# A change to a kernel

A Trainium2 kernel in raw Bass. Each change is traced through the code before it is run; then its result is given, and at the end why.

## The inputs

The reference program's inputs, by name, type and shape:

~~~text
x: float32 [2, 2048, 512]
itok_B_0_15: int32 [2]
itok_B_0_7: int32 [2]
L0_cond_down_W: float32 [128, 512]
L0_cond_down_b: float32 [128]
L0_cond_up_W: float32 [512, 128]
L0_cond_up_b: float32 [512]
L0_cond_expert_W: float32 [16, 128, 128]
L0_cond_expert_b: float32 [16, 128]
L0_cond_domain_emb: float32 [16, 128]
L0_cond_ln_gamma: float32 [512]
L0_cond_ln_beta: float32 [512]
L1_cond_Wi: float32 [8, 512, 2048]
L1_cond_bi: float32 [8, 2048]
L1_cond_Wo: float32 [8, 2048, 512]
L1_cond_bo: float32 [8, 512]
L1_cond_gamma: float32 [8, 512]
L1_cond_beta: float32 [8, 512]
~~~

## The kernel

This version passes the check below. Parts that the changes do not touch are left out, as marked.

~~~python
from contextlib import ExitStack
import concourse.bass as bass
from concourse import mybir
ALU = mybir.AluOpType
ACT = mybir.ActivationFunctionType
F32 = mybir.dt.float32
F32R = mybir.dt.float32r
I32 = mybir.dt.int32
P = 128
BATCH, SEQ, D = 2, 2048, 512
A = 128
FF = 2048
E0, E1 = 16, 8
EPS0, EPS1 = 1e-5, 1e-12
TOK = 512
SUB = TOK // P
KD = D // P
CH = FF // P
BLK = 32
TILES = BATCH * SEQ // TOK
PER_BATCH = SEQ // TOK
WI_AHEAD, WO_AHEAD = 4, 2
WI_RING, WO_RING, H_RING = 4, 4, 4
UP_AT, NORM_AT, TURN_AT, SPLIT_AT = (4, 6, 8, 10), (5, 7, 9, 11), (6, 8, 10, 12), (7, 9, 11, 13)
WARM = (11, 1, 7, 8)
EARLY = 4
LATE = 4
def adapter_ffn(nc, xT_d, x_d, ids_d, down_d, upW_d, exp_d, vec0_d, w_d, bi_d, vec1_d, out_d):
    with ExitStack() as ctx:
        def sb(name, shape, dt=F32):
            return ctx.enter_context(nc.sbuf_tensor(name, shape, dt))
        def sem(name):
            return ctx.enter_context(nc.semaphore(name))
# ... lines 34 to 37 left out
        rows = sb("rows", [P, 2, SUB, D])
        h = sb("h", [P, H_RING, 2, TOK], F32R)
        xt_raw = sb("xt_raw", [P, KD, TOK])
# ... lines 41 to 43 left out
        up_w = sb("up_w", [P, 2, D], F32R)
        exp_w = sb("exp_w", [P, 2, A], F32R)
# ... lines 46 to 48 left out
        down_raw = sb("down_raw", [P, D + 1])
        up_raw = rows[:, 1, 0, :]
        exp_raw = sb("exp_raw", [P, BATCH, A + 2])
        exp_off = down_raw[:, 0:A]
        ident = sb("ident", [P, P])
        up_b = sb("up_b", [P, BATCH, D])
        vec0 = sb("vec0", [P, 2, D])
        g0, be0 = vec0[:, 0, :], vec0[:, 1, :]
        vec1 = sb("vec1", [P, BATCH, 3, D])
        bi = sb("bi", [P, BATCH, CH])
        hid_b = sb("hid_b", [P, 1])
        ids_all = sb("ids_all", [P, BATCH], I32)
        valid = sb("valid", [P, 3, BATCH])
        ids = sb("ids", [1, 4, BATCH], I32)
        idx = sb("idx", [1, 2, BATCH], I32)
# ... lines 64 to 66 left out
        stats = [sb(f"stats{i}", [P, SUB, 6]) for i in range(2)]
        mv = [sb(f"mv{i}", [P, SUB, 2]) for i in range(2)]
        var = [sb(f"var{i}", [P, SUB]) for i in range(2)]
        rstd = [sb(f"rstd{i}", [P, SUB]) for i in range(2)]
        ps_h = ctx.enter_context(nc.psum_tensor("ps_h", [P, 2, TOK], F32))
        acc = ctx.enter_context(nc.psum_tensor("acc", [P, SUB, D], F32))
        ps0 = ctx.enter_context(nc.psum_tensor("ps0", [P, 2, TOK], F32))
        def xt_part(u, k):
            return x1t[1][:, :, k, :] if isinstance(u, int) and u == 0 else xt[:, k % 2, :, :]
        def hidden_bank(t, c):
            return acc[:, c - 2, :] if isinstance(t, int) and t == 0 and c in (2, 3) else ps_h[:, c % 2, :]
        ids_landed = sem("ids_landed")
        ids_all_landed = sem("ids_all_landed")
        down_landed, up_landed, up_b_landed = sem("down_landed"), sem("up_landed"), sem("up_b_landed")
        exp_landed = [sem(f"exp_landed{b}") for b in range(BATCH)]
        vec0_landed = sem("vec0_landed")
        ffn_landed = [sem(f"ffn_landed{b}") for b in range(BATCH)]
        xt_first = [sem(f"xt_first{k}") for k in range(KD)]
        xt_landed = sem("xt_landed")
        rows_landed = [sem(f"rows_landed{s}") for s in range(SUB)]
# ... lines 87 to 90 left out
        const_ready = sem("const_ready")
        down_w_hi, down_w_ready = sem("down_w_hi"), sem("down_w_ready")
        up_w_hi, up_w_ready = sem("up_w_hi"), sem("up_w_ready")
        exp_w_ready, exp_b_ready = sem("exp_w_ready"), sem("exp_b_ready")
        fold_done, fold_hi, fold_split = sem("fold_done"), sem("fold_hi"), sem("fold_split")
        bias_done, up_b_ready = sem("bias_done"), sem("up_b_ready")
# ... lines 97 to 100 left out
        sum_ready = [sem("sum0_ready"), sem("sum1_ready")]
# ... lines 102 to 107 left out
        xb_ready = sem("xb_ready")
        stats_ready = [sem("stats0_ready"), sem("stats1_ready")]
# ... lines 110 to 117 left out
        x1_ready, y_ready = sem("x1_ready"), sem("y_ready")
        x1t_hi, x1t_split = sem("x1t_hi"), sem("x1t_split")
        res_ready = sem("res_ready")
        def wait(eng, s, value):
            if not isinstance(value, int) or value > 0:
                eng.wait_ge(s, value)
        def ahead(t, bt, bu, c):
            return (t, bt, c) if c < CH else (t + 1, bu, c - CH)
        def for_tiles(eng, tile):
            tile(0, 0, 0, 0)
            with eng.Fori(0, (TILES - 2) // 2) as i:
                tile(2 * i + 1, 1, i // 2, (i + 1) // 2)
                tile(2 * i + 2, 0, (i + 1) // 2, (i + 1) // 2)
            tile(TILES - 1, (TILES - 1) % 2, BATCH - 1, None)
        block = ctx.enter_context(nc.Block())
        @block.sync
        def _(sp):
            sp.dma_start(ids[:, 0:2, :], ids_d.rearrange("p (i b) -> p i b", b=BATCH)).then_inc(ids_landed, 16)
            sp.dma_start(down_raw[:, :], down_d).then_inc(down_landed, 16)
            for k in range(KD):
                sp.dma_start(xt_raw[:, k, :], xT_d[0, :, k, :]).then_inc(xt_first[k], 16)
                if k == 0:
                    sp.dma_start(ids_all[:, :], ids_d[:, 0:BATCH].to_broadcast([P, BATCH])).then_inc(ids_all_landed, 16)
            sp.dma_start(up_raw, upW_d).then_inc(up_landed, 16)
            sp.dma_start(up_b[:, 1:2, :], vec0_d[:, 0:1, :].to_broadcast([P, 1, D])).then_inc(up_b_landed, 16)
            sp.wait_ge(idx_ready, 2)
            e0 = [sp.value_load(idx[0:1, 0, b:b + 1], min_val=0, max_val=E0 - 1) for b in range(BATCH)]
            e1 = [sp.value_load(idx[0:1, 1, b:b + 1], min_val=0, max_val=E1 - 1) for b in range(BATCH)]
            def load_w(b, c):
                sp.dma_start(w_raw[:, c, :, :], w_d[e1[b], c, :, :, :]).then_inc(w_landed[c], 16)
            def load_ffn(b):
                sp.dma_start(bi[:, b, :], bi_d[e1[b], :, :]).then_inc(ffn_landed[b], 16)
                sp.dma_start(vec1[:, b, :, :], vec1_d[e1[b], :, :, :].to_broadcast([P, 3, D])).then_inc(ffn_landed[b], 16)
            sp.dma_start(exp_raw[:, 0, :], exp_d[e0[0], :, :]).then_inc(exp_landed[0], 16)
            for s in range(SUB):
                sp.dma_start(rows[:, 0, s, :], x_d[0, s, :, :]).then_inc(rows_landed[s], 16)
            sp.dma_start(vec0[:, :, :], vec0_d[:, 1:3, :].to_broadcast([P, 2, D])).then_inc(vec0_landed, 16)
            load_w(0, 0)
            load_w(0, 1)
            load_ffn(0)
            load_w(0, 2)
            load_w(0, 3)
            sp.dma_start(exp_raw[:, 1, :], exp_d[e0[1], :, :]).then_inc(exp_landed[1], 16)
            sp.wait_ge(xt_split, KD)
            sp.dma_start(xt_raw[:, :, :], xT_d[1, :, :, :]).then_inc(xt_landed, 16)
            for c in range(4, CH):
                load_w(0, c)
            for s in range(SUB):
                sp.wait_ge(xb_ready, s + 1)
                sp.dma_start(rows[:, 1, s, :], x_d[1, s, :, :]).then_inc(rows_landed[s], 16)
            load_ffn(1)
            def load_xt(u):
                sp.wait_ge(xt_split, KD * u)
                sp.dma_start(xt_raw[:, :, :], xT_d[u, :, :, :]).then_inc(xt_landed, 16)
            def store_y(t, s, parity):
                if t < TILES - 1:
                    sp.wait_ge(y_ready, SUB * t + s + 1)
                elif s < SUB - 1:
                    sp.wait_ge(y_added, s + 1)
                else:
                    sp.wait_ge(y_ready, SUB * t + 1)
                sp.dma_start(out_d[t, s, :, :], rows[:, parity, s, :]).then_inc(y_stored[s], 16)
            def load_rows(u, s, parity):
                sp.wait_ge(y_stored[s], 16 * (u - 1))
                sp.dma_start(rows[:, parity, s, :], x_d[u, s, :, :]).then_inc(rows_landed[s], 16)
            def turn(t, parity, xt_too):
                if xt_too:
                    load_xt(t + 2)
                store_y(t - 1, 0, 1 - parity)
                for s in range(1, SUB):
                    store_y(t - 1, s, 1 - parity)
                    load_rows(t + 1, s - 1, 1 - parity)
                load_rows(t + 1, SUB - 1, 1 - parity)
# ... lines 191 to 205 left out
        def _(pool):
            pool.memset(ident[:, :], 0.0).then_inc(const_ready, 1)
            pool.memset(neghalf[:, :], -0.5).then_inc(const_ready, 1)
            pool.wait_ge(const_ready, 2)
            pool.affine_select(out=ident[:, :], in_=ident[:, :], compare_op=ALU.not_equal, fill=1.0, base=0,
                               pattern=[[-1, P]], channel_multiplier=1).then_inc(const_ready, 1)
            def wi_rest(t, c):
                pool.wait_ge(wi_hi, CH * t + c + 1)
                slot = wi[:, c % WI_RING, :, :, :]
                pool.tensor_tensor(slot[:, 1], w_raw[:, c, 0, :].rearrange("p (k i) -> p k i", k=KD),
                                   slot[:, 0].bitcast(F32), ALU.subtract).then_inc(wi_lo, 1)
            def wo_rest(t, c):
                pool.wait_ge(wo_hi, CH * t + c + 1)
                slot = wo[:, c % WO_RING, :, :]
                pool.tensor_tensor(slot[:, 1], w_raw[:, c, 1, :], slot[:, 0].bitcast(F32),
                                   ALU.subtract).then_inc(wo_lo, 1)
            def inverse_root(blk, t, s):
                pool.wait_ge(var_ready[blk], SUB * t + s + 1)
                pool.tensor_tensor(rstd[blk][:, s:s + 1], var[blk][:, s:s + 1], neghalf[:, :],
                                   ALU.pow).then_inc(rstd_ready[blk], 1)
            def add_up_bias(u, bu, s, parity):
                pool.wait_ge(rows_landed[s], 16 * (u + 1))
                pool.sem_inc(rows_seen, 1)
                r = rows[:, parity, s, :]
                pool.tensor_tensor(r, r, up_b[:, bu, :], ALU.add).then_inc(xb_ready, 1)
            def add_out_bias(u, bu, s, parity):
                pool.wait_ge(turned, SUB * u + s + 1)
                pool.sem_inc(turned_seen, 1)
                r = rows[:, parity, s, :]
                pool.tensor_tensor(r, r, vec1[:, bu, 0, :], ALU.add).then_inc(res_ready, 1)
            def times_gamma(s):
                pool.wait_ge(act_centered, s + 1)
                r = rows[:, 1, s, :]
                pool.tensor_tensor(r, r, vec1[:, BATCH - 1, 1, :], ALU.mult).then_inc(times_gamma_done, 1)
            def add_beta(s, scaled, count):
                pool.wait_ge(scaled, count)
                r = rows[:, 1, s, :]
                pool.tensor_tensor(r, r, vec1[:, BATCH - 1, 2, :], ALU.add).then_inc(y_added, 1)
            pool.wait_ge(down_w_hi, 1)
            pool.tensor_tensor(down_w[:, 1, :, :], down_raw[:, 0:D].rearrange("p (k i) -> p k i", k=KD),
                               down_w[:, 0, :, :].bitcast(F32), ALU.subtract).then_inc(down_w_ready, 1)
            pool.wait_ge(up_w_hi, 1)
            pool.tensor_tensor(up_w[:, 1, :], up_raw, up_w[:, 0, :].bitcast(F32), ALU.subtract).then_inc(up_w_ready, 1)
            pool.wait_ge(up_b_landed, 16)
            for s in range(SUB):
                add_up_bias(0, 1, s, 0)
            inverse_root(0, 0, 0)
            inverse_root(0, 0, 1)
            wi_rest(0, 0)
            wi_rest(0, 1)
            wi_rest(0, 2)
            wi_rest(0, 3)
            inverse_root(0, 0, 2)
            inverse_root(0, 0, 3)
            wo_rest(0, 0)
            wo_rest(0, 1)
            pool.wait_ge(up_b_ready, 1)
            pool.wait_ge(ffn_landed[0], 32)
            for s in range(SUB):
                add_out_bias(0, 0, s, 0)
            def tile(t, parity, bt, bu):
                more = bu is not None
                for c in range(CH):
                    if more or c + WI_AHEAD < CH:
                        wi_rest(*ahead(t, bt, bu, c + WI_AHEAD)[::2])
                    if c in (1, 2, 3, 4) and not (isinstance(t, int) and t == 0):
                        inverse_root(1, t - 1, c - 1)
                    if more and c in NORM_AT:
                        inverse_root(0, t + 1, NORM_AT.index(c))
                    if more or c + WO_AHEAD < CH:
                        wo_rest(*ahead(t, bt, bu, c + WO_AHEAD)[::2])
                    if more and c in (3, 4, 5, 6):
                        add_up_bias(t + 1, bu, c - 3, 1 - parity)
                    if more and c in SPLIT_AT:
                        add_out_bias(t + 1, bu, SPLIT_AT.index(c), 1 - parity)
                    if isinstance(t, int) and t == 0 and c == CH - 1:
                        pool.wait_ge(up_b_ready, 2)
                        pool.wait_ge(ffn_landed[1], 32)
            for_tiles(pool, tile)
            t = TILES - 1
            inverse_root(1, t, 0)
# ... lines 287 to 293 left out
            add_beta(2, act_scaled, 2)
        @block.scalar
        def _(act):
            act.wait_ge(const_ready, 2)
            act.activation(warm[:, :], neghalf[:, :], ACT.Gelu)
            def xt_round(u, k):
                if isinstance(u, int) and u == 0:
                    act.wait_ge(xt_first[k], 16)
                else:
                    act.wait_ge(xt_landed, 16 * u)
                    act.wait_ge(down_done, KD * u + k - 1)
                act.activation(xt_part(u, k)[:, 0], xt_raw[:, k, :], ACT.Copy).then_inc(xt_hi, 1)
            def hidden(u):
                act.wait_ge(down_done, KD * (u + 1))
                act.activation(hid[:, 0, :], ps0[:, 0, :], ACT.Gelu, bias=down_raw[:, D:D + 1])
                act.activation(ps0[:, 0, :], ps0[:, 0, :], ACT.Gelu, bias=down_raw[:, D:D + 1]).then_inc(hid_hi, 1)
            def fold_round(b):
                act.wait_ge(fold_done, b + 1)
                act.activation(fold_w[:, b, 0, :], ps0[:, 1, :], ACT.Copy).then_inc(fold_hi, 1)
            def x1t_round(u, s, parity):
                act.wait_ge(turned, SUB * u + s + 1)
                act.activation(x1t[parity][:, 0, :, s * P:(s + 1) * P],
                               ps0[:, s % 2, :].rearrange("p (k i) -> p k i", k=KD), ACT.Copy).then_inc(x1t_hi, 1)
            def wi_round(t, bt, c):
                act.wait_ge(w_landed[c], 16 * (bt + 1))
                wait(act, mm1_done, CH * t + c - WI_RING + 1)
                act.activation(wi[:, c % WI_RING, 0, :, :],
                               w_raw[:, c, 0, :].rearrange("p (k i) -> p k i", k=KD), ACT.Copy).then_inc(wi_hi, 1)
            def wo_round(t, bt, c):
                act.wait_ge(w_landed[c], 16 * (bt + 1))
                wait(act, mm2_done, SUB * (CH * t + c - WO_RING + 1))
                act.activation(wo[:, c % WO_RING, 0, :], w_raw[:, c, 1, :], ACT.Copy).then_inc(wo_hi, 1)
# ... lines 326 to 352 left out
            def tile(t, parity, bt, bu):
                more = bu is not None
                for c in range(CH):
                    if more and c in SPLIT_AT:
                        x1t_round(t + 1, SPLIT_AT.index(c), 1 - parity)
                    if more and c in (0, 1):
                        xt_round(t + 1, 2 * c)
                        xt_round(t + 1, 2 * c + 1)
                    if more or c + WI_AHEAD < CH:
                        wi_round(*ahead(t, bt, bu, c + WI_AHEAD))
                    if more or c + WO_AHEAD < CH:
                        wo_round(*ahead(t, bt, bu, c + WO_AHEAD))
                    if isinstance(t, int) and t == 0 and c + 2 < EARLY:
                        pass
                    elif c + 2 < CH:
                        gelu(t, c + 2, parity)
                    elif more:
                        gelu(t + 1, c + 2 - CH, 1 - parity)
                    if more and c == 1:
                        hidden(t + 1)
                    if isinstance(t, int) and t == 0 and c == 3:
                        fold_round(1)
            for_tiles(act, tile)
            def center(s):
                act.wait_ge(negmean_ready, s + 1)
                r = rows[:, 1, s, :]
                act.activation(r, r, ACT.Identity, bias=negmean[:, s:s + 1]).then_inc(act_centered, 1)
            def scale(s, count):
                act.wait_ge(times_gamma_done, count)
                act.wait_ge(rstd_ready[1], SUB * (TILES - 1) + s + 1)
                r = rows[:, 1, s, :]
                act.activation(r, r, ACT.Identity, scale=rstd[1][:, s:s + 1]).then_inc(act_scaled, 1)
# ... lines 385 to 390 left out
        def _(dve):
            steps = [0]
            def step(ins):
                steps[0] += 1
                ins.then_inc(setup_step, 1)
                dve.wait_ge(setup_step, steps[0])
            dve.wait_ge(ids_landed, 16)
            dve.tensor_scalar(idx[:, 0, :], ids[:, 0, :], 0.0, float(E0 - 1), ALU.max, ALU.min).then_inc(idx_ready, 1)
            step(dve.tensor_scalar(ids[:, 2, :], ids[:, 1, :], 0.0, float(E1), ALU.is_lt, ALU.mult))
            step(dve.tensor_tensor(ids[:, 3, :], ids[:, 1, :], ids[:, 2, :], ALU.add))
            dve.tensor_scalar(idx[:, 1, :], ids[:, 3, :], 0.0, float(E1 - 1), ALU.max, ALU.min).then_inc(idx_ready, 1)
            def split(dst_hi, dst_lo, src):
                step(dve.tensor_copy(dst_hi, src))
                step(dve.tensor_tensor(dst_lo, src, dst_hi.bitcast(F32), ALU.subtract))
            def chunks(a, n=KD):
                return a.rearrange("p (k i) -> p k i", k=n)
            def xt_rest(u, k):
                dve.wait_ge(xt_hi, KD * u + k + 1)
                part = xt_part(u, k)
                dve.tensor_tensor(part[:, 1], xt_raw[:, k, :], part[:, 0].bitcast(F32),
                                  ALU.subtract).then_inc(xt_split, 1)
            def hid_rest(u):
                dve.wait_ge(hid_hi, u + 1)
                dve.tensor_tensor(hid[:, 1, :], ps0[:, 0, :], hid[:, 0, :].bitcast(F32),
                                  ALU.subtract).then_inc(hid_split, 1)
            def fold_rest(b):
                dve.wait_ge(fold_hi, b + 1)
                dve.tensor_tensor(fold_w[:, b, 1, :], ps0[:, 1, :], fold_w[:, b, 0, :].bitcast(F32),
                                  ALU.subtract).then_inc(fold_split, 1)
            def up_bias(b, bank):
                dve.wait_ge(bias_done, b + 1)
                dve.tensor_tensor(up_b[:, b, :], bank, up_b[:, 1, :], ALU.add).then_inc(up_b_ready, 1)
            def normalize(blk, t, subs, row, gamma, beta, eps, done):
                for s in subs:
                    dve.wait_ge(sum_ready[blk], SUB * t + s + 1)
                    dve.bn_stats(stats[blk][:, s, :], row(s)).then_inc(stats_ready[blk], 1)
                for s in subs:
                    dve.wait_ge(stats_ready[blk], SUB * t + s + 1)
                    dve.sem_inc(stats_seen[blk], 1)
                    dve.bn_aggr(mv[blk][:, s, :], stats[blk][:, s, :]).then_inc(mv_ready[blk], 1)
                for s in subs:
                    dve.wait_ge(mv_ready[blk], SUB * t + s + 1)
                    dve.tensor_scalar(var[blk][:, s:s + 1], mv[blk][:, s, 1:2], eps, None,
                                      ALU.add).then_inc(var_ready[blk], 1)
                for s in subs:
                    dve.scalar_tensor_tensor(out=row(s), in0=row(s), scalar=mv[blk][:, s, 0:1], in1=gamma,
                                             op0=ALU.subtract, op1=ALU.mult).then_inc(centered[blk], 1)
                for s in subs:
                    before = SUB - 1 if isinstance(t, int) and blk == 1 and t == TILES - 1 else 0
                    dve.wait_ge(centered[blk], SUB * t + s + 1 - before)
                    dve.wait_ge(rstd_ready[blk], SUB * t + s + 1)
                    dve.scalar_tensor_tensor(out=row(s), in0=row(s), scalar=rstd[blk][:, s:s + 1], in1=beta,
                                             op0=ALU.mult, op1=ALU.add).then_inc(done, 1)
            def adapter_sum(u, s, parity, bank):
                r = rows[:, parity, s, :]
                dve.wait_ge(up_done, SUB * u + s + 1)
                dve.wait_ge(xb_ready, SUB * u + s + 1)
                dve.tensor_tensor(r, bank, r, ALU.add).then_inc(sum_ready[0], 1)
            def adapter_rows(u, subs, parity):
                normalize(0, u, subs, lambda s: rows[:, parity, s, :], g0, be0, EPS0, x1_ready)
            def turn_blocks(u, s, parity):
                dve.wait_ge(x1_ready, SUB * u + s + 1)
                for q in range(P // BLK):
                    for g in range(P // BLK):
                        src = chunks(rows[q * BLK:(q + 1) * BLK, parity, s, :])[:, :, g * BLK:(g + 1) * BLK]
                        dst = chunks(ps0[g * BLK:(g + 1) * BLK, s % 2, :])[:, :, q * BLK:(q + 1) * BLK]
                        last = dve.transpose(dst, src)
                last.then_inc(turned, 1)
            def x1t_rest(u, s, parity):
                dve.wait_ge(x1t_hi, SUB * u + s + 1)
                part = x1t[parity][:, :, :, s * P:(s + 1) * P]
                dve.tensor_tensor(part[:, 1], chunks(ps0[:, s % 2, :]), part[:, 0].bitcast(F32),
                                  ALU.subtract).then_inc(x1t_split, 1)
            def h_rest(t, c):
                dve.wait_ge(gelu_done, CH * t + c + 1)
                dve.tensor_tensor(h[:, c % H_RING, 1, :], hidden_bank(t, c), h[:, c % H_RING, 0, :].bitcast(F32),
                                  ALU.subtract).then_inc(h_split, 1)
            def take_acc(t, s, parity):
                if isinstance(t, int) and t == TILES - 1:
# ... lines 470 to 473 left out
                r = rows[:, parity, s, :]
                dve.tensor_tensor(r, acc[:, s, :], r, ALU.add).then_inc(sum_ready[1], 1)
            def out_rows(t, bt, subs, parity):
                normalize(1, t, subs, lambda s: rows[:, parity, s, :], vec1[:, bt, 1, :], vec1[:, bt, 2, :],
                          EPS1, y_ready)
            def start_shared(t, s, parity):
                dve.wait_ge(sum_ready[1], SUB * t + s + 1)
                dve.bn_stats(stats[1][:, s, :], rows[:, parity, s, :]).then_inc(stats_ready[1], 1)
                dve.wait_ge(stats_ready[1], SUB * t + s + 1)
                dve.bn_aggr(mv[1][:, s, :], stats[1][:, s, :]).then_inc(mv_ready[1], 1)
                dve.wait_ge(mv_ready[1], SUB * t + s + 1)
                dve.tensor_scalar(negmean[:, s:s + 1], mv[1][:, s, 0:1], -1.0, None, ALU.mult).then_inc(negmean_ready, 1)
                dve.tensor_scalar(var[1][:, s:s + 1], mv[1][:, s, 1:2], EPS1, None, ALU.add).then_inc(var_ready[1], 1)
            def end_shared(t, s, parity):
                dve.wait_ge(act_centered, s + 1)
                dve.wait_ge(rstd_ready[1], SUB * t + s + 1)
                r = rows[:, parity, s, :]
                dve.scalar_tensor_tensor(out=r, in0=r, scalar=rstd[1][:, s:s + 1], in1=vec1[:, BATCH - 1, 1, :],
                                         op0=ALU.mult, op1=ALU.mult).then_inc(dve_scaled, 1)
            def expert_matrix(b):
                dve.wait_ge(down_w_ready, 1)
                step(dve.tensor_scalar(exp_off[:, :], ident[:, :], valid[:, 1, b:b + 1], None, ALU.mult))
                dve.wait_ge(exp_landed[b], 16)
                w = exp_raw[:, b, 0:A]
                step(dve.scalar_tensor_tensor(out=w, in0=w, scalar=valid[:, 0, b:b + 1], in1=exp_off[:, :],
                                              op0=ALU.mult, op1=ALU.add))
                step(dve.tensor_copy(exp_w[:, 0, :], w))
                dve.tensor_tensor(exp_w[:, 1, :], w, exp_w[:, 0, :].bitcast(F32), ALU.subtract).then_inc(exp_w_ready, 1)
                step(dve.tensor_tensor(hid_b[:, :], exp_raw[:, b, A:A + 1], valid[:, 0, b:b + 1], ALU.mult))
                step(dve.tensor_tensor(hid_b[:, :], hid_b[:, :], exp_raw[:, b, A + 1:A + 2], ALU.add))
                wide = hid_b[:, :].to_broadcast([P, P])
                step(dve.tensor_copy(exp_b[:, 0, :], wide))
                dve.tensor_tensor(exp_b[:, 1, :], wide, exp_b[:, 0, :].bitcast(F32), ALU.subtract).then_inc(exp_b_ready, 1)
            dve.wait_ge(down_landed, 16)
            dve.tensor_copy(down_w[:, 0, :, :], chunks(down_raw[:, 0:D])).then_inc(down_w_hi, 1)
            for k in range(KD):
                xt_rest(0, k)
                if k == 1:
                    dve.wait_ge(ids_all_landed, 16)
                    step(dve.tensor_scalar(valid[:, 0, :], ids_all[:, :], 0.0, None, ALU.is_ge))
                    step(dve.tensor_scalar(valid[:, 1, :], ids_all[:, :], float(E0), None, ALU.is_lt))
                    step(dve.tensor_tensor(valid[:, 0, :], valid[:, 0, :], valid[:, 1, :], ALU.mult))
                    step(dve.tensor_scalar(valid[:, 1, :], valid[:, 0, :], -1.0, 1.0, ALU.mult, ALU.add))
            dve.wait_ge(const_ready, 3)
            expert_matrix(0)
            hid_rest(0)
            fold_rest(0)
            adapter_sum(0, 0, 0, acc[:, 0, :])
            adapter_sum(0, 1, 0, acc[:, 1, :])
            dve.wait_ge(vec0_landed, 16)
            adapter_rows(0, (0, 1), 0)
            adapter_sum(0, 2, 0, acc[:, 2, :])
            dve.wait_ge(up_b_landed, 16)
            up_bias(0, ps_h[:, 0, :])
            x1t_rest(0, 0, 0)
            x1t_rest(0, 1, 0)
            adapter_sum(0, 3, 0, acc[:, 3, :])
            adapter_rows(0, (2, 3), 0)
            x1t_rest(0, 2, 0)
            x1t_rest(0, 3, 0)
            dve.wait_ge(ffn_landed[0], 32)
            dve.tensor_copy(bi_now[:, 0, :], bi[:, 0, :]).then_inc(bi_now_ready, 1)
            for c in range(EARLY):
                h_rest(0, c)
            def tile(t, parity, bt, bu):
                more = bu is not None
                for c in range(CH):
                    if more and c in (0, 1):
                        xt_rest(t + 1, 2 * c)
                        xt_rest(t + 1, 2 * c + 1)
                    if more and c == 0:
                        dve.tensor_copy(bi_now[:, 1 - parity, :], bi[:, bu, :]).then_inc(bi_now_ready, 1)
                    if more and c == 2:
                        hid_rest(t + 1)
                    if c == 2 and isinstance(t, int) and t == 0:
                        expert_matrix(1)
                    if c == 4 and isinstance(t, int) and t == 0:
                        fold_rest(1)
                    if c == 5 and isinstance(t, int) and t == 0:
                        up_bias(1, ps0[:, 1, :])
                    if c in (1, 2, 3, 4) and not (isinstance(t, int) and t == 0):
                        out_rows(t - 1, (t - 1) // PER_BATCH, (c - 1,), 1 - parity)
                    if c == 9 and isinstance(t, int) and t == 0:
                        dve.wait_ge(ffn_landed[1], 32)
                    if more and c in SPLIT_AT:
                        x1t_rest(t + 1, SPLIT_AT.index(c), 1 - parity)
                    if more and c in NORM_AT:
                        s = NORM_AT.index(c)
                        adapter_sum(t + 1, s, 1 - parity, ps0[:, s % 2, :])
                        adapter_rows(t + 1, (s,), 1 - parity)
                    if more and c in TURN_AT:
                        turn_blocks(t + 1, TURN_AT.index(c), 1 - parity)
                    if isinstance(t, int) and t == 0 and c + 2 < EARLY:
                        pass
                    elif more or c + 2 < CH:
                        h_rest(*ahead(t, bt, bu, c + 2)[::2])
                for s in range(SUB):
                    take_acc(t, s, parity)
                    if not more and s < SUB - 1:
                        if s == 2:
                            end_shared(t, 1, parity)
                        start_shared(t, s, parity)
                    elif not more:
                        out_rows(t, BATCH - 1, (s,), parity)
            for_tiles(dve, tile)
        @block.tensor
        def _(pe):
            def three(out, left, right, start, stop):
                pe.matmul(out, left[0], right[0], start=start, stop=False)
                pe.matmul(out, left[0], right[1], start=False, stop=False)
                return pe.matmul(out, left[1], right[0], start=False, stop=stop)
            def up_products(bank, c, parity, a, b):
                for k in range(KD):
                    last = three(bank[:, a:b], [wi[:, c % WI_RING, i, k, :] for i in (0, 1)],
                                 [x1t[parity][:, i, k, a:b] for i in (0, 1)], k == 0, k == KD - 1)
                return last
            def up_layer(t, c, parity):
                n = CH * t + c
                pe.wait_ge(wi_lo, n + 1)
                if c == 0:
                    pe.wait_ge(x1t_split, SUB * (t + 1))
                wait(pe, h_split, n - 1)
                up_products(ps_h[:, c % 2, :], c, parity, 0, TOK).then_inc(mm1_done, 1)
            def down_product(c, s):
                three(acc[:, s, :], [h[:, c % H_RING, i, s * P:(s + 1) * P] for i in (0, 1)],
                      [wo[:, c % WO_RING, i, :] for i in (0, 1)], c == 0, c == CH - 1).then_inc(mm2_done, 1)
# ... lines 600 to 610 left out
            def adapter_down(u, k):
                pe.wait_ge(xt_split, KD * u + k + 1)
                if k == 0:
                    wait(pe, x1t_split, SUB * u - 1)
                three(ps0[:, 0, :], [down_w[:, i, k, :] for i in (0, 1)], [xt_part(u, k)[:, i] for i in (0, 1)],
                      k == 0, k == KD - 1).then_inc(down_done, 1)
            def fold_product(b):
                pe.wait_ge(exp_w_ready, b + 1)
                pe.wait_ge(up_w_ready, 1)
                wait(pe, x1t_split, SUB * b)
                three(ps0[:, 1, :], [exp_w[:, i, :] for i in (0, 1)], [up_w[:, i, :] for i in (0, 1)],
                      True, True).then_inc(fold_done, 1)
            def bias_product(b, bank, alone=True):
                pe.wait_ge(exp_b_ready, b + 1)
                return three(bank, [exp_b[:, i, :] for i in (0, 1)], [up_w[:, i, :] for i in (0, 1)], True, alone)
            def adapter_up(u, bu, s, bank, alone=True):
                pe.wait_ge(hid_split, u + 1)
                three(bank, [hid[:, i, s * P:(s + 1) * P] for i in (0, 1)],
                      [fold_w[:, bu, i, :] for i in (0, 1)], alone, True).then_inc(up_done, 1)
            def turn(s):
                pe.wait_ge(x1_ready, s + 1)
                for k in range(KD):
                    last = pe.transpose(ps0[:, s % 2, k * P:(k + 1) * P], rows[:, 0, s, k * P:(k + 1) * P], ident[:, :])
                last.then_inc(turned, 1)
            def keep_warm(n, bank):
                for _ in range(n):
                    pe.matmul(bank[:, 0:P], ident[:, :], ident[:, :], start=True, stop=True)
            def early_products(c, s):
                pe.wait_ge(wi_lo, c + 1)
                return up_products(hidden_bank(0, c), c, 0, (s - 1) * P, (s + 1) * P)
            pe.wait_ge(const_ready, 3)
            keep_warm(WARM[0], ps_h[:, 1, :])
            pe.wait_ge(down_w_ready, 1)
            for k in range(KD):
                adapter_down(0, k)
# ... lines 646 to 650 left out
                        bias_product(0, acc[:, i, :], alone=False)
                pe.wait_ge(fold_split, 1)
                adapter_up(0, 0, s, acc[:, s, :], alone=False)
            bias_product(0, ps_h[:, 0, :]).then_inc(bias_done, 1)
            keep_warm(WARM[2], ps_h[:, 1, :])
            turn(0)
            turn(1)
            keep_warm(WARM[3], ps_h[:, 1, :])
            pe.wait_ge(x1t_split, 2)
            pe.wait_ge(up_b_ready, 1)
            for c in range(EARLY - 1):
                early_products(c, 1)
            turn(2)
            turn(3)
            early_products(EARLY - 1, 1)
            pe.wait_ge(x1t_split, SUB)
            for c in range(EARLY):
                early_products(c, SUB - 1).then_inc(mm1_done, 1)
            def tile(t, parity, bt, bu):
                more = bu is not None
                for c in range(CH):
                    early = isinstance(t, int) and t == 0 and c + 2 < EARLY
                    if early:
                        pass
                    elif c + 2 < CH:
                        up_layer(t, c + 2, parity)
                    elif more:
                        up_layer(t + 1, c + 2 - CH, 1 - parity)
                    if early:
                        down_layer(t, c)
                    if more and c in (0, 1):
                        adapter_down(t + 1, 2 * c)
                        adapter_down(t + 1, 2 * c + 1)
                    if c == 3 and isinstance(t, int) and t == 0:
                        fold_product(1)
                    if c == 4 and isinstance(t, int) and t == 0:
                        pe.wait_ge(fold_split, 2)
                        bias_product(1, ps0[:, 1, :]).then_inc(bias_done, 1)
                    if more and c in UP_AT:
                        s = UP_AT.index(c)
                        if s:
                            pe.wait_ge(x1t_split, SUB * (t + 1) + s - 1)
                        if s == 1 and isinstance(t, int) and t == 0:
                            pe.wait_ge(up_b_ready, 2)
                        adapter_up(t + 1, bu, s, ps0[:, s % 2, :])
                    if early:
                        pass
                    elif more or c < CH - LATE:
                        down_layer(t, c)
                    elif c == CH - 1:
                        order = [(s, j) for s in range(SUB) for j in range(CH - LATE, CH)]
                        order[LATE - 1:LATE + 1] = order[LATE:LATE - 2:-1]
                        for s, j in order:
                            if s == 0:
                                pe.wait_ge(wo_lo, CH * t + j + 1)
                                pe.wait_ge(h_split, CH * t + j + 1)
                            down_product(j, s)
            for_tiles(pe, tile)
def kernel(x, itok_B_0_15, itok_B_0_7, L0_cond_down_W, L0_cond_down_b, L0_cond_up_W, L0_cond_up_b,
# ... lines 710 to 735 left out
    ins, args = {}, []
    for name, a in arrays.items():
        a = np.ascontiguousarray(a)
        ins[f"in_{name}"] = a
        args.append(nc.dram_tensor(f"in_{name}", a.shape, mybir.dt.from_np(a.dtype), kind="ExternalInput").ap())
    args.append(nc.dram_tensor("out", (TILES, SUB, P, D), F32, kind="ExternalOutput").ap())
# ... lines 742 to 745 left out
~~~

## The check

Each version is built for the chip and then run in the instruction-level simulator with its race detector on. The run must end, and the outputs must be finite and agree with the reference within bounds. A version can fail by a data race, a semaphore race, a deadlock, NaN or inf, wrong values, a read of memory that it has not written, or a refusal by the build. The simulator fills memory that was never written with NaN and refuses most reads of bytes that still belong to an earlier tile.

## Change 1, to the kernel above

~~~diff
--- before.py
+++ after.py
@@ -22,7 +22,7 @@
 WI_AHEAD, WO_AHEAD = 4, 2
 WI_RING, WO_RING, H_RING = 4, 4, 4
 UP_AT, NORM_AT, TURN_AT, SPLIT_AT = (4, 6, 8, 10), (5, 7, 9, 11), (6, 8, 10, 12), (7, 9, 11, 13)
-WARM = (11, 1, 7, 8)
+WARM = (14, 1, 12, 6)
 EARLY = 4
 LATE = 4
 def adapter_ffn(nc, xT_d, x_d, ids_d, down_d, upW_d, exp_d, vec0_d, w_d, bi_d, vec1_d, out_d):
@@ -76,10 +76,12 @@
         def hidden_bank(t, c):
             return acc[:, c - 2, :] if isinstance(t, int) and t == 0 and c in (2, 3) else ps_h[:, c % 2, :]
         ids_landed = sem("ids_landed")
+        valid_ready, pool_step = sem("valid_ready"), sem("pool_step")
         ids_all_landed = sem("ids_all_landed")
         down_landed, up_landed, up_b_landed = sem("down_landed"), sem("up_landed"), sem("up_b_landed")
         exp_landed = [sem(f"exp_landed{b}") for b in range(BATCH)]
         vec0_landed = sem("vec0_landed")
+        bi_landed = [sem(f"bi_landed{b}") for b in range(BATCH)]
         ffn_landed = [sem(f"ffn_landed{b}") for b in range(BATCH)]
         xt_first = [sem(f"xt_first{k}") for k in range(KD)]
         xt_landed = sem("xt_landed")
@@ -133,31 +135,30 @@
         @block.sync
         def _(sp):
             sp.dma_start(ids[:, 0:2, :], ids_d.rearrange("p (i b) -> p i b", b=BATCH)).then_inc(ids_landed, 16)
-            sp.dma_start(down_raw[:, :], down_d).then_inc(down_landed, 16)
-            for k in range(KD):
-                sp.dma_start(xt_raw[:, k, :], xT_d[0, :, k, :]).then_inc(xt_first[k], 16)
-                if k == 0:
-                    sp.dma_start(ids_all[:, :], ids_d[:, 0:BATCH].to_broadcast([P, BATCH])).then_inc(ids_all_landed, 16)
+            sp.dma_start(ids_all[:, :], ids_d[:, 0:BATCH].to_broadcast([P, BATCH])).then_inc(ids_all_landed, 16)
             sp.dma_start(up_raw, upW_d).then_inc(up_landed, 16)
-            sp.dma_start(up_b[:, 1:2, :], vec0_d[:, 0:1, :].to_broadcast([P, 1, D])).then_inc(up_b_landed, 16)
             sp.wait_ge(idx_ready, 2)
-            e0 = [sp.value_load(idx[0:1, 0, b:b + 1], min_val=0, max_val=E0 - 1) for b in range(BATCH)]
+            def load_exp(b):
+                e = sp.value_load(idx[0:1, 0, b:b + 1], min_val=0, max_val=E0 - 1)
+                sp.dma_start(exp_raw[:, b, :], exp_d[e, :, :]).then_inc(exp_landed[b], 16)
+            load_exp(0)
+            for s in range(SUB):
+                sp.dma_start(rows[:, 0, s, :], x_d[0, s, :, :]).then_inc(rows_landed[s], 16)
+                if s == 0:
+                    sp.dma_start(up_b[:, 1:2, :], vec0_d[:, 0:1, :].to_broadcast([P, 1, D])).then_inc(up_b_landed, 16)
             e1 = [sp.value_load(idx[0:1, 1, b:b + 1], min_val=0, max_val=E1 - 1) for b in range(BATCH)]
             def load_w(b, c):
                 sp.dma_start(w_raw[:, c, :, :], w_d[e1[b], c, :, :, :]).then_inc(w_landed[c], 16)
             def load_ffn(b):
-                sp.dma_start(bi[:, b, :], bi_d[e1[b], :, :]).then_inc(ffn_landed[b], 16)
+                sp.dma_start(bi[:, b, :], bi_d[e1[b], :, :]).then_inc(bi_landed[b], 16)
                 sp.dma_start(vec1[:, b, :, :], vec1_d[e1[b], :, :, :].to_broadcast([P, 3, D])).then_inc(ffn_landed[b], 16)
-            sp.dma_start(exp_raw[:, 0, :], exp_d[e0[0], :, :]).then_inc(exp_landed[0], 16)
-            for s in range(SUB):
-                sp.dma_start(rows[:, 0, s, :], x_d[0, s, :, :]).then_inc(rows_landed[s], 16)
+            load_w(0, 0)
             sp.dma_start(vec0[:, :, :], vec0_d[:, 1:3, :].to_broadcast([P, 2, D])).then_inc(vec0_landed, 16)
-            load_w(0, 0)
             load_w(0, 1)
-            load_ffn(0)
             load_w(0, 2)
             load_w(0, 3)
-            sp.dma_start(exp_raw[:, 1, :], exp_d[e0[1], :, :]).then_inc(exp_landed[1], 16)
+            load_ffn(0)
+            load_exp(1)
             sp.wait_ge(xt_split, KD)
             sp.dma_start(xt_raw[:, :, :], xT_d[1, :, :, :]).then_inc(xt_landed, 16)
             for c in range(4, CH):
@@ -241,11 +242,23 @@
                 pool.wait_ge(scaled, count)
                 r = rows[:, 1, s, :]
                 pool.tensor_tensor(r, r, vec1[:, BATCH - 1, 2, :], ALU.add).then_inc(y_added, 1)
+            steps = [0]
+            def step(ins):
+                steps[0] += 1
+                ins.then_inc(pool_step, 1)
+                pool.wait_ge(pool_step, steps[0])
             pool.wait_ge(down_w_hi, 1)
             pool.tensor_tensor(down_w[:, 1, :, :], down_raw[:, 0:D].rearrange("p (k i) -> p k i", k=KD),
                                down_w[:, 0, :, :].bitcast(F32), ALU.subtract).then_inc(down_w_ready, 1)
-            pool.wait_ge(up_w_hi, 1)
-            pool.tensor_tensor(up_w[:, 1, :], up_raw, up_w[:, 0, :].bitcast(F32), ALU.subtract).then_inc(up_w_ready, 1)
+            pool.wait_ge(valid_ready, 1)
+            pool.wait_ge(down_w_ready, 1)
+            step(pool.tensor_scalar(exp_off[:, :], ident[:, :], valid[:, 1, 0:1], None, ALU.mult))
+            pool.wait_ge(exp_landed[0], 16)
+            w = exp_raw[:, 0, 0:A]
+            step(pool.tensor_scalar(w, w, valid[:, 0, 0:1], None, ALU.mult))
+            step(pool.tensor_tensor(w, w, exp_off[:, :], ALU.add))
+            step(pool.tensor_copy(exp_w[:, 0, :], w))
+            pool.tensor_tensor(exp_w[:, 1, :], w, exp_w[:, 0, :].bitcast(F32), ALU.subtract).then_inc(exp_w_ready, 1)
             pool.wait_ge(up_b_landed, 16)
             for s in range(SUB):
                 add_up_bias(0, 1, s, 0)
@@ -253,14 +266,13 @@
             inverse_root(0, 0, 1)
             wi_rest(0, 0)
             wi_rest(0, 1)
+            inverse_root(0, 0, 2)
+            inverse_root(0, 0, 3)
             wi_rest(0, 2)
             wi_rest(0, 3)
-            inverse_root(0, 0, 2)
-            inverse_root(0, 0, 3)
             wo_rest(0, 0)
             wo_rest(0, 1)
-            pool.wait_ge(up_b_ready, 1)
-            pool.wait_ge(ffn_landed[0], 32)
+            pool.wait_ge(ffn_landed[0], 16)
             for s in range(SUB):
                 add_out_bias(0, 0, s, 0)
             def tile(t, parity, bt, bu):
@@ -274,13 +286,15 @@
                         inverse_root(0, t + 1, NORM_AT.index(c))
                     if more or c + WO_AHEAD < CH:
                         wo_rest(*ahead(t, bt, bu, c + WO_AHEAD)[::2])
+                    if c == 3 and isinstance(t, int) and t == 0:
+                        pool.wait_ge(up_b_ready, 1)
                     if more and c in (3, 4, 5, 6):
                         add_up_bias(t + 1, bu, c - 3, 1 - parity)
                     if more and c in SPLIT_AT:
                         add_out_bias(t + 1, bu, SPLIT_AT.index(c), 1 - parity)
                     if isinstance(t, int) and t == 0 and c == CH - 1:
                         pool.wait_ge(up_b_ready, 2)
-                        pool.wait_ge(ffn_landed[1], 32)
+                        pool.wait_ge(ffn_landed[1], 16)
             for_tiles(pool, tile)
             t = TILES - 1
             inverse_root(1, t, 0)
@@ -294,6 +308,9 @@
             add_beta(2, act_scaled, 2)
         @block.scalar
         def _(act):
+            act.dma_start(down_raw[:, :], down_d).then_inc(down_landed, 16)
+            for k in range(KD):
+                act.dma_start(xt_raw[:, k, :], xT_d[0, :, k, :]).then_inc(xt_first[k], 16)
             act.wait_ge(const_ready, 2)
             act.activation(warm[:, :], neghalf[:, :], ACT.Gelu)
             def xt_round(u, k):
@@ -420,10 +437,10 @@
             def up_bias(b, bank):
                 dve.wait_ge(bias_done, b + 1)
                 dve.tensor_tensor(up_b[:, b, :], bank, up_b[:, 1, :], ALU.add).then_inc(up_b_ready, 1)
-            def normalize(blk, t, subs, row, gamma, beta, eps, done):
+            def normalize(blk, t, subs, part, row, gamma, beta, eps, done):
                 for s in subs:
                     dve.wait_ge(sum_ready[blk], SUB * t + s + 1)
-                    dve.bn_stats(stats[blk][:, s, :], row(s)).then_inc(stats_ready[blk], 1)
+                    dve.bn_stats(stats[blk][:, s, :], part(s)).then_inc(stats_ready[blk], 1)
                 for s in subs:
                     dve.wait_ge(stats_ready[blk], SUB * t + s + 1)
                     dve.sem_inc(stats_seen[blk], 1)
@@ -433,21 +450,21 @@
                     dve.tensor_scalar(var[blk][:, s:s + 1], mv[blk][:, s, 1:2], eps, None,
                                       ALU.add).then_inc(var_ready[blk], 1)
                 for s in subs:
-                    dve.scalar_tensor_tensor(out=row(s), in0=row(s), scalar=mv[blk][:, s, 0:1], in1=gamma,
+                    dve.scalar_tensor_tensor(out=part(s), in0=part(s), scalar=mv[blk][:, s, 0:1], in1=gamma,
                                              op0=ALU.subtract, op1=ALU.mult).then_inc(centered[blk], 1)
                 for s in subs:
                     before = SUB - 1 if isinstance(t, int) and blk == 1 and t == TILES - 1 else 0
                     dve.wait_ge(centered[blk], SUB * t + s + 1 - before)
                     dve.wait_ge(rstd_ready[blk], SUB * t + s + 1)
-                    dve.scalar_tensor_tensor(out=row(s), in0=row(s), scalar=rstd[blk][:, s:s + 1], in1=beta,
+                    dve.scalar_tensor_tensor(out=row(s), in0=part(s), scalar=rstd[blk][:, s:s + 1], in1=beta,
                                              op0=ALU.mult, op1=ALU.add).then_inc(done, 1)
             def adapter_sum(u, s, parity, bank):
                 r = rows[:, parity, s, :]
                 dve.wait_ge(up_done, SUB * u + s + 1)
                 dve.wait_ge(xb_ready, SUB * u + s + 1)
-                dve.tensor_tensor(r, bank, r, ALU.add).then_inc(sum_ready[0], 1)
-            def adapter_rows(u, subs, parity):
-                normalize(0, u, subs, lambda s: rows[:, parity, s, :], g0, be0, EPS0, x1_ready)
+                dve.tensor_tensor(bank, bank, r, ALU.add).then_inc(sum_ready[0], 1)
+            def adapter_rows(u, subs, parity, bank):
+                normalize(0, u, subs, bank, lambda s: rows[:, parity, s, :], g0, be0, EPS0, x1_ready)
             def turn_blocks(u, s, parity):
                 dve.wait_ge(x1_ready, SUB * u + s + 1)
                 for q in range(P // BLK):
@@ -474,7 +491,8 @@
                 r = rows[:, parity, s, :]
                 dve.tensor_tensor(r, acc[:, s, :], r, ALU.add).then_inc(sum_ready[1], 1)
             def out_rows(t, bt, subs, parity):
-                normalize(1, t, subs, lambda s: rows[:, parity, s, :], vec1[:, bt, 1, :], vec1[:, bt, 2, :],
+                row = lambda s: rows[:, parity, s, :]
+                normalize(1, t, subs, row, row, vec1[:, bt, 1, :], vec1[:, bt, 2, :],
                           EPS1, y_ready)
             def start_shared(t, s, parity):
                 dve.wait_ge(sum_ready[1], SUB * t + s + 1)
@@ -491,7 +509,6 @@
                 dve.scalar_tensor_tensor(out=r, in0=r, scalar=rstd[1][:, s:s + 1], in1=vec1[:, BATCH - 1, 1, :],
                                          op0=ALU.mult, op1=ALU.mult).then_inc(dve_scaled, 1)
             def expert_matrix(b):
-                dve.wait_ge(down_w_ready, 1)
                 step(dve.tensor_scalar(exp_off[:, :], ident[:, :], valid[:, 1, b:b + 1], None, ALU.mult))
                 dve.wait_ge(exp_landed[b], 16)
                 w = exp_raw[:, b, 0:A]
@@ -499,42 +516,46 @@
                                               op0=ALU.mult, op1=ALU.add))
                 step(dve.tensor_copy(exp_w[:, 0, :], w))
                 dve.tensor_tensor(exp_w[:, 1, :], w, exp_w[:, 0, :].bitcast(F32), ALU.subtract).then_inc(exp_w_ready, 1)
+            def expert_bias(b):
+                dve.wait_ge(exp_landed[b], 16)
                 step(dve.tensor_tensor(hid_b[:, :], exp_raw[:, b, A:A + 1], valid[:, 0, b:b + 1], ALU.mult))
                 step(dve.tensor_tensor(hid_b[:, :], hid_b[:, :], exp_raw[:, b, A + 1:A + 2], ALU.add))
                 wide = hid_b[:, :].to_broadcast([P, P])
                 step(dve.tensor_copy(exp_b[:, 0, :], wide))
                 dve.tensor_tensor(exp_b[:, 1, :], wide, exp_b[:, 0, :].bitcast(F32), ALU.subtract).then_inc(exp_b_ready, 1)
+            dve.wait_ge(ids_all_landed, 16)
+            step(dve.tensor_scalar(valid[:, 0, :], ids_all[:, :], 0.0, None, ALU.is_ge))
+            step(dve.tensor_scalar(valid[:, 1, :], ids_all[:, :], float(E0), None, ALU.is_lt))
+            step(dve.tensor_tensor(valid[:, 0, :], valid[:, 0, :], valid[:, 1, :], ALU.mult))
+            dve.tensor_scalar(valid[:, 1, :], valid[:, 0, :], -1.0, 1.0, ALU.mult, ALU.add).then_inc(valid_ready, 1)
             dve.wait_ge(down_landed, 16)
             dve.tensor_copy(down_w[:, 0, :, :], chunks(down_raw[:, 0:D])).then_inc(down_w_hi, 1)
             for k in range(KD):
                 xt_rest(0, k)
-                if k == 1:
-                    dve.wait_ge(ids_all_landed, 16)
-                    step(dve.tensor_scalar(valid[:, 0, :], ids_all[:, :], 0.0, None, ALU.is_ge))
-                    step(dve.tensor_scalar(valid[:, 1, :], ids_all[:, :], float(E0), None, ALU.is_lt))
-                    step(dve.tensor_tensor(valid[:, 0, :], valid[:, 0, :], valid[:, 1, :], ALU.mult))
-                    step(dve.tensor_scalar(valid[:, 1, :], valid[:, 0, :], -1.0, 1.0, ALU.mult, ALU.add))
-            dve.wait_ge(const_ready, 3)
-            expert_matrix(0)
+            dve.wait_ge(up_w_hi, 1)
+            dve.tensor_tensor(up_w[:, 1, :], up_raw, up_w[:, 0, :].bitcast(F32), ALU.subtract).then_inc(up_w_ready, 1)
+            dve.wait_ge(valid_ready, 1)
+            expert_bias(0)
             hid_rest(0)
             fold_rest(0)
-            adapter_sum(0, 0, 0, acc[:, 0, :])
-            adapter_sum(0, 1, 0, acc[:, 1, :])
+            def acc_part(s):
+                return acc[:, s, :]
+            adapter_sum(0, 0, 0, acc_part(0))
+            adapter_sum(0, 1, 0, acc_part(1))
             dve.wait_ge(vec0_landed, 16)
-            adapter_rows(0, (0, 1), 0)
-            adapter_sum(0, 2, 0, acc[:, 2, :])
-            dve.wait_ge(up_b_landed, 16)
-            up_bias(0, ps_h[:, 0, :])
+            adapter_rows(0, (0, 1), 0, acc_part)
+            adapter_sum(0, 2, 0, acc_part(2))
             x1t_rest(0, 0, 0)
             x1t_rest(0, 1, 0)
-            adapter_sum(0, 3, 0, acc[:, 3, :])
-            adapter_rows(0, (2, 3), 0)
+            adapter_sum(0, 3, 0, acc_part(3))
+            adapter_rows(0, (2, 3), 0, acc_part)
             x1t_rest(0, 2, 0)
             x1t_rest(0, 3, 0)
-            dve.wait_ge(ffn_landed[0], 32)
+            dve.wait_ge(bi_landed[0], 16)
             dve.tensor_copy(bi_now[:, 0, :], bi[:, 0, :]).then_inc(bi_now_ready, 1)
             for c in range(EARLY):
                 h_rest(0, c)
+            up_bias(0, ps0[:, 1, :])
             def tile(t, parity, bt, bu):
                 more = bu is not None
                 for c in range(CH):
@@ -546,7 +567,10 @@
                     if more and c == 2:
                         hid_rest(t + 1)
                     if c == 2 and isinstance(t, int) and t == 0:
+                        dve.wait_ge(exp_w_ready, 1)
+                        dve.wait_ge(fold_done, 1)
                         expert_matrix(1)
+                        expert_bias(1)
                     if c == 4 and isinstance(t, int) and t == 0:
                         fold_rest(1)
                     if c == 5 and isinstance(t, int) and t == 0:
@@ -554,13 +578,15 @@
                     if c in (1, 2, 3, 4) and not (isinstance(t, int) and t == 0):
                         out_rows(t - 1, (t - 1) // PER_BATCH, (c - 1,), 1 - parity)
                     if c == 9 and isinstance(t, int) and t == 0:
-                        dve.wait_ge(ffn_landed[1], 32)
+                        dve.wait_ge(bi_landed[1], 16)
+                        for b in range(BATCH):
+                            dve.wait_ge(ffn_landed[b], 16)
                     if more and c in SPLIT_AT:
                         x1t_rest(t + 1, SPLIT_AT.index(c), 1 - parity)
                     if more and c in NORM_AT:
                         s = NORM_AT.index(c)
                         adapter_sum(t + 1, s, 1 - parity, ps0[:, s % 2, :])
-                        adapter_rows(t + 1, (s,), 1 - parity)
+                        adapter_rows(t + 1, (s,), 1 - parity, lambda s: ps0[:, s % 2, :])
                     if more and c in TURN_AT:
                         turn_blocks(t + 1, TURN_AT.index(c), 1 - parity)
                     if isinstance(t, int) and t == 0 and c + 2 < EARLY:
@@ -651,13 +677,11 @@
                         bias_product(0, acc[:, i, :], alone=False)
                 pe.wait_ge(fold_split, 1)
                 adapter_up(0, 0, s, acc[:, s, :], alone=False)
-            bias_product(0, ps_h[:, 0, :]).then_inc(bias_done, 1)
             keep_warm(WARM[2], ps_h[:, 1, :])
             turn(0)
             turn(1)
             keep_warm(WARM[3], ps_h[:, 1, :])
             pe.wait_ge(x1t_split, 2)
-            pe.wait_ge(up_b_ready, 1)
             for c in range(EARLY - 1):
                 early_products(c, 1)
             turn(2)
@@ -666,6 +690,7 @@
             pe.wait_ge(x1t_split, SUB)
             for c in range(EARLY):
                 early_products(c, SUB - 1).then_inc(mm1_done, 1)
+            bias_product(0, ps0[:, 1, :]).then_inc(bias_done, 1)
             def tile(t, parity, bt, bu):
                 more = bu is not None
                 for c in range(CH):
~~~

### Trace

1. The hunks, in order.
 - `WARM` becomes `(14, 1, 12, 6)`; new semaphores `valid_ready`, `pool_step`, `bi_landed`.
 - SP: `down_raw` and `xt_raw` loads leave for ACT; `ids_all` moves up; `exp_raw`, `rows`, `up_b`, `w_raw` loads are reordered; `bi` gets its own semaphore.
 - Pool: loses the `up_w` low part; gains the matrix half of expert 0 (`exp_off`, `exp_raw`, `exp_w`); some waits move.
 - ACT: five DMAs at the front.
 - DVE: `normalize` gets `part` beside `row`, so sums stay in PSUM (`acc` or `ps0`); `expert_matrix` is split with `expert_bias`; `valid` is computed first; DVE takes the `up_w` low part; `up_bias(0)` moves to `ps0[:, 1, :]`.
 - PE: `bias_product(0, ...)` moves after the early products, into `ps0[:, 1, :]`.

2. `valid`. The first three DVE operations are each wrapped in `step`; the fourth ends in `.then_inc(valid_ready, 1)`. Pool waits `valid_ready` at 1 before it reads `valid[:, 1, 0:1]`, and DVE waits it before `expert_bias(0)`. Both slots are written by then. Closed.

3. Pool reads `ident` with no wait at 3 on `const_ready`. Can `affine_select` still be running? Pool waits `down_w_ready` at 1, which its own later subtract raises. The Trainium skill's GPSIMD page says an instruction completes when all eight cores are done, and a core starts N+1 only after finishing its share of N. So completion of the later subtract covers the earlier `affine_select`. The same wait orders the read of `down_raw[:, 0:D]` before `exp_off`, which aliases it, is overwritten. The other reader of those columns is the DVE copy that raised `down_w_hi`. `hidden` uses column D, which is disjoint.

4. `exp_w_ready` now has two raisers: Pool for 0, DVE for 1. Could the DVE increment meet the wait for 1? DVE runs `dve.wait_ge(exp_w_ready, 1)` before `expert_matrix(1)`, so Pool's increment comes first. `dve.wait_ge(fold_done, 1)` also keeps `exp_w` until `fold_product(0)` has read it. For `exp_b`, `up_bias(0, ...)` waits `bias_done` at 1 before the tiles, so PE's last read of the expert-0 bias precedes `expert_bias(1)`. Closed.

5. PSUM sums. `dve.tensor_tensor(bank, bank, r, ALU.add)` has one PSUM input, one SBUF input and a 4-byte output; the two `scalar_tensor_tensor` calls likewise have one PSUM tensor input each. These are legal by the PSUM page of the Trainium skill.
 Does PE overwrite a bank too soon? `early_products(2, 1)` writes `acc[:, 0, :]` after `x1t_split` reaches 2, and `x1t_rest(0, 1, 0)` follows `adapter_rows(0, (0, 1), ...)` on DVE. `early_products(3, 1)` into `acc[:, 1, :]` has the same cover. Banks 2 and 3 of `acc` are last read in `adapter_rows(0, (2, 3), ...)`, before the split count reaches 4.
 In a middle tile, s=2: `adapter_up` into `ps0[:, 0, :]` waits `x1t_split` at `SUB * (t + 1) + 1`, so subtile 0 has left that bank. `turn_blocks` is on DVE behind `x1_ready`. Closed.

6. `bias_product(0, ps0[:, 1, :])` follows `pe.wait_ge(x1t_split, SUB)`, so subtile 3 has been read out. The next writer, `fold_product(1)`, waits `exp_w_ready` at 2, raised by DVE after `up_bias(0, ...)`. Pool's use of `up_b[:, 0, :]` at c=3 comes after the moved `pool.wait_ge(up_b_ready, 1)`. The removed `up_b_landed` wait on DVE is replaced through `xb_ready`: Pool waited `up_b_landed` before raising it, and `adapter_sum` waits it. Closed.

7. `bi` and `vec1`. DVE waits `bi_landed[0]` before `bi_now`, and at c=9 of tile 0 it waits `bi_landed[1]` and both `ffn_landed`. `out_rows`, the first DVE read of `vec1`, runs from tile 1. Pool waits `ffn_landed[0]` at 16 before `add_out_bias`. Closed.

8. The moved `up_w` subtract. Its source is `up_raw = rows[:, 1, 0, :]`, the bytes that SP later refills. Which wait keeps the refill away? The refill is:
 `sp.wait_ge(xb_ready, s + 1)` then `sp.dma_start(rows[:, 1, s, :], x_d[1, s, :, :])`, with s=0, so the wait is `xb_ready` at 1.
 In the old code Pool ran `pool.wait_ge(up_w_hi, 1)` and its own subtract of `up_raw` before `add_up_bias(0, 1, 0, 0)`, which raises `xb_ready` to 1. Both the rounding and the subtract were therefore behind the refill's wait.

9. The new Pool stream up to that increment waits `const_ready` 2, `down_w_hi` 1, `valid_ready` 1, `down_w_ready` 1, `exp_landed[0]` 16, its own `pool_step` values, `up_b_landed` 16 and `rows_landed[0]` 16. None follows the subtract. `down_w_hi` and `valid_ready` come from DVE, but earlier in its stream.
 The DVE stream is: `valid`, `down_w_hi`, `xt_rest(0, 0..3)`, then `dve.wait_ge(up_w_hi, 1)` and `dve.tensor_tensor(up_w[:, 1, :], up_raw, ...)`.

10. Could another SP wait close it? Before the refill SP also runs `sp.wait_ge(xt_split, KD)`, that is 4. Its fourth increment is `xt_rest(0, 3)`, the instruction just before the `up_w` subtract; completion of an earlier instruction says nothing of the later one. `load_w(0, c)` for c = 4 to 15 carries no wait. `idx_ready` is older still.
 `up_w_ready`, the semaphore the subtract raises, is waited on by PE in `fold_product`; no chain from there reaches `xb_ready` at 1, since Pool's first `add_up_bias` calls need only landed loads.
 So the DVE read of `rows[:, 1, 0, :]` and the DMA write of those bytes have no order.

11. Does time separate them? Twelve weight loads are issued before the refill, but issue without a wait is not completion, and the DMA page of the Trainium skill gives ordering only through completion semaphores. A likely gap in time is not an order, and a happens-before detector would report it. ACT's rounding of `up_raw` lost the same Pool wait; its place is in left-out lines, so it is not needed for the finding.

12. Remaining places. `load_exp(1)` reloads an index from `idx`, which nothing rewrites. Can DVE waiting on `up_w_hi` stall everything? PE's `adapter_down(0, k)` needs only `xt_split` and `down_w_ready`, both raised ahead of that wait, so no printed cycle appears. ACT's new DMAs write fresh buffers. `keep_warm` writes a scratch bank.

13. Weighing. Sums, banks, expert split and biases close on printed waits. The fault found is the refill of `rows[:, 1, 0, :]` against the DVE subtract reading `up_raw`. It lacks an order on every schedule, though in time the read probably comes first, so values would likely be right. The forecast is a data race.

Verdict before the run: it fails with a data race (chance of passing: 10 in 100).

### Result

The version failed with a data race.

~~~text
RaceCondition: Single-core race (core 0)
WRITE(rows) without proper synchronization with prior op READ(rows) which is DVE instruction #14, but this WRITE is only synchronized with DVE instructions through #13. The current op is SDMA packets on HWDGE queue of SP (qSPDynamicHW) engines 0,1,2,3,4,5,6,7,8,9,10,11,12,13,14,15 (#30 on engine 0).
Prior Instruction I-1985 : DVE TensorTensor wait:S[up_w_hi]>=1 out=[dt.float32r@up_w_set+512:[[1024, 128], [1, 512]]] in=[dt.float32@rows_set+2048:[[4096, 128], [1, 512]], dt.float32@up_w_set:[[1024, 128], [1, 512]]] op=AluOpType.subtract  update:S[up_w_ready]++1
Current Instruction I-201 :  SP DMACopy wait:S[xb_ready]>=1 out=[dt.float32@rows_set+2048:[[4096, 128], [1, 512]]] in=[dt.float32@in_x_set+262144:[[512, 128], [1, 512]]] queue=qSPDynamicHW mode=Copy oob_is_err=True cce_op=AluOpType.bypass single_packet=False ant_dge_precooked=True  update:S[rows_landed0]+=16
~~~

## Trying a fix

Steps 8 to 10 found this. I-1985, DVE #14, reads `up_raw`; I-201, the SP refill, waits only `xb_ready` at 1 and is ordered with DVE through #13. A repair must put the moved subtract before the refill; an SP wait on `up_w_ready` does.

~~~diff
--- before.py
+++ after.py
@@ -164,4 +164,5 @@
             for c in range(4, CH):
                 load_w(0, c)
+            sp.wait_ge(up_w_ready, 1)
             for s in range(SUB):
                 sp.wait_ge(xb_ready, s + 1)
~~~

The subtract raises `up_w_ready` on completion, so its read precedes the refill; its own wait on `up_w_hi` likely covers the rounding on ACT too. The count reaches 1 once and never changes, and the DVE prefix needs no data of this refill, so no printed cycle appears. The other slices of `rows` in the loop do not alias `up_raw`. What remains is a fault hidden behind the first one, likely in left-out lines or the moved PSUM work. Chance of passing: 86 in 100.

The patched version passed the check.

The run confirms that the wait on `up_w_ready` closes the reported pair and that no second fault was hidden; the patched version was not run on a chip. The patch cures the fault. It gives up only letting the refill start while the subtract still runs. That the wait also covers ACT's rounding rests on left-out lines, as the forecast says with its "likely".

## Why change 1 failed

The deciding rule, used in step 11: order between a DMA and another engine's access to the same bytes comes from waits on completion. A DMA that overwrites bytes which another engine reads therefore needs a wait that is met only after that read has completed: on the read's own semaphore, or on one whose increment is ordered after the read. Before the change, Pool's own program order supplied this, because the subtract stood ahead of the first increment of `xb_ready`.

On a chip nothing orders the two either, so a late subtract would read new `x` rows as `up_w` data. Damage is possible, though likely rare, since twelve weight loads are issued first; not run.

The trace in hindsight. Steps 8 to 10 decided it, and they hold.

Step 3 holds as well. It does not examine DVE's dropped `const_ready` wait, but DVE's only remaining read of `ident`, in `expert_matrix(1)`, comes after `dve.wait_ge(exp_w_ready, 1)`, which Pool meets after its `affine_select`.

Step 11 noted that ACT's rounding lost Pool's wait and left it to unprinted lines. The subtract waits `up_w_hi`, likely raised by that rounding, so the wait on `up_w_ready` likely covers that read too; the patched version passes. Step 12's doubt about a stall is settled by the pass. Step 5 did not trace the left-out PE lines that fill `acc`; the pass raises no fault there.

To carry over. When a read of a buffer that shares bytes with a later DMA target moves to another engine, check that the DMA's wait still follows that read's completion, not merely the instruction before it.
